# A change to a kernel

A Trainium2 kernel in raw Bass. Each change is traced through the code before it is run; then its result is given, and at the end why.

## The inputs

From the reference program:

~~~python
kernel_name = 'mk_gnn_resnorm_d4_gnn_r16_6ef9b5'
~~~

The reference program's inputs, by name, type and shape:

~~~text
x: float32 [3125, 512]
src: int32 [50000]
dst: int32 [50000]
edge_attr_4: float32 [50000, 4]
edge_weight: float32 [50000]
L0_gnn_W: float32 [512, 512]
L0_gnn_W_edge: float32 [4, 512]
L0_gnn_att_src: float32 [4, 128]
L0_gnn_att_dst: float32 [4, 128]
L0_gnn_att_edge: float32 [4, 128]
L0_gnn_bias: float32 [512]
L0_gnn_gamma: float32 [512]
L0_gnn_beta: float32 [512]
L1_gnn_W1: float32 [512, 256]
L1_gnn_b1: float32 [256]
L1_gnn_W2: float32 [256, 512]
L1_gnn_b2: float32 [512]
L2_gnn_W_self: float32 [512, 512]
L2_gnn_b_self: float32 [512]
L2_gnn_W_neigh: float32 [512, 512]
L2_gnn_b_neigh: float32 [512]
L3_gnn_weight: float32 [512, 512]
L3_gnn_bias: float32 [512]
~~~

## The kernel

This version passes the check below. Parts that the changes do not touch are left out, as marked.

~~~python
from contextlib import ExitStack
import concourse.bass as bass
from concourse import mybir
FP = mybir.dt.float32
I32 = mybir.dt.int32
BF = mybir.dt.bfloat16
ALU = mybir.AluOpType
ACT = mybir.ActivationFunctionType
AX = mybir.AxisListType
P = 128
N_NODES, F, HEADS, N_EDGES, HID = 3125, 512, 4, 50000, 256
C = F // HEADS
NT = -(-N_NODES // P)
NODES_PAD = NT * P
LAST_ROWS = N_NODES - (NT - 1) * P
BT = 8
G = 4
EC = -(-N_EDGES // (P * G)) * G
GROUPS = EC // G
EDGES_PAD = P * EC
NB = NT + 1
HOT_COLS, CNT_COLS, ROW_GROUPS, LOW_ROWS = 28, 14, 7, 98
ROW_EDGES = ROW_GROUPS * G * P
assert EC % HOT_COLS == 0 and EC % LOW_ROWS == 0 and EC % CNT_COLS == 0 and GROUPS % ROW_GROUPS == 0
PAIRS_USED = -(-N_EDGES // P) + NT
TILES = -(-PAIRS_USED // (4 * BT)) * 4 * BT
TILES_PAD = TILES + 3 * BT
SLOTS = P * EC
UNUSED = SLOTS + EDGES_PAD - N_EDGES
SPAN = 512
ROWS_T = SLOTS // SPAN
TAIL = (SLOTS - N_EDGES) // 2
assert TAIL * 2 == SLOTS - N_EDGES and TAIL <= P
assert SLOTS % SPAN == 0 and ROWS_T <= P
# ... lines 35 to 41 stand in the diff
BIG = 1e30
ACCW = F + 12
DEN, DEG, ABOVE = F, F + HEADS, F + HEADS + 1
ATT = 2 * HEADS + 1
SC_EACH = 7
TINY = 1e-30
class Chain:
    def __init__(self, eng, sem, base=0):
        self.eng, self.sem, self.base, self.n = eng, sem, base, 0
    def run(self, instruction):
        instruction.then_inc(self.sem, 1)
        self.n += 1
        self.eng.wait_ge(self.sem, self.base + self.n)
# ... lines 55 to 81 left out
def registers(nc, engine, table, row, j, low, high):
    _, values = nc.values_load_multi_w_load_instructions(
        table[row:row + 1, bass.ds(j, BT)], engines=[engine], min_val=low, max_val=high,
        skip_runtime_bounds_check_because="the numbers are clamped, or counts of tiles and pairs")
    return values
def at_least_one(eng, held, values):
    for to, value in zip(held, values):
        eng.reg_alu(to, value, 1, op=ALU.max)
# ... lines 90 to 93 left out
    def __init__(self, nc, name):
        self.nc, self.name, self.ctx, self.sems = nc, name, ExitStack(), []
# ... lines 96 to 102 left out
    def sb(self, name, shape, dt=FP):
        return self.ctx.enter_context(self.nc.sbuf_tensor(f"{self.name}_{name}", shape, dt))
    def ps(self, name, shape):
        return self.ctx.enter_context(self.nc.psum_tensor(f"{self.name}_{name}", shape, FP))
    def sem(self, name):
        self.sems.append(self.nc.alloc_semaphore(f"{self.name}_{name}"))
        return self.sems[-1]
class Lanes:
    def __init__(self, s, name, count):
        self.sems, self.used = [s.sem(f"{name}{i}") for i in range(count)], 0
    def next(self, eng):
        n = len(self.sems)
        sem = self.sems[self.used % n]
# ... lines 116 to 121 left out
        for i, sem in enumerate(self.sems[:self.used]):
            eng.wait_ge(sem, (self.used - i + n - 1) // n * 16)
def scatter_by_src(nc, s, first, groups, records, slots, table):
    row, rec = s.sb("sc_row", [P, 2, SC_EACH], I32), s.sb("sc_rec", [P, 2, SC_EACH, REC_SRC])
# ... lines 126 to 208 left out
            att, att_t = one.sb("att", [2 * HEADS, P]), one.sb("att_t", [P, 2, HEADS])
# ... lines 210 to 336 left out
                    def copy(step, to):
                        act.wait_ge(x_turned, step + 1)
                        act.copy(to, (p_had, p_h)[step % 2][:, :].rearrange("p (i n) -> p i n", i=F // P)).then_inc(x_copied, 1)
# ... lines 340 to 463 left out
            rows = two.sb("rows", [P, 2, 2, ROW_EDGES], BF)
# ... lines 465 to 678 left out
                    c.run(dve.tensor_copy(src_slots[:, :], slot_f[:, :]))
def selection(dve, k, sel, base, need, rows):
# ... lines 681 to 687 stand in the diff
        same, fall = s.sb("same", [R, SPAN + 1]), s.sb("fall", [R, SPAN + 1])
        up = s.sb("up", [P, P])
# ... lines 690 to 698 stand in the diff
        ends_f, ends_b = s.sb("ends_f", [2 * HEADS, 2 * R]), s.sb("ends_b", [HEADS, 2 * R])
        carry_f, carry_b = s.sb("carry_f", [2 * HEADS, R + 1]), s.sb("carry_b", [HEADS, R + 1])
# ... lines 701 to 712 stand in the diff
        p_tab = s.ps("p_tab", [P, F])
        p_t = [s.ps(f"p_t{i}", [P, F]) for i in range(4)]
        loaded, nodes_loaded, own, filled = (s.sem(n) for n in ("loaded", "nodes_loaded", "own", "filled"))
        before_row, flagged, next_row, scanned, ends_turned, ends_copied = (s.sem(n) for n in (
            "before_row", "flagged", "next_row", "scanned", "ends_turned", "ends_copied"))
        carried, carry_turned, carry_copied = (s.sem(n) for n in ("carried", "carry_turned", "carry_copied"))
        above_ready, below_ready, exped, turned, evicted = (s.sem(n) for n in (
# ... lines 720 to 727 stand in the diff
        scatters = background(s)
        with nc.Block() as block:
            @block.sync
            def _(sp):
                sp.dma_start(nt[:, :, :].rearrange("p r f -> p (r f)"),
                             node_rows[0:SLOTS, :].rearrange("(p r) f -> p (r f)", p=R)).then_inc(nodes_loaded, 16)
                sp.dma_start(zt[:, :, :].rearrange("p r f -> p (r f)"),
# ... lines 735 to 741 stand in the diff
            @block.tensor
            def _(pe):
# ... lines 744 to 755 left out
                def turn(c):
                    free(c)
                    for i in range(SPAN // P):
                        last = pe.transpose(p_t[c % 4][:, i * R:(i + 1) * R], channel(c)[:, i * P:(i + 1) * P], k.ident[0:R, 0:R])
                    last.then_inc(turned, 1)
                def spread(c, channel, counts):
                    free(c)
                    for i in range(SPAN // P):
# ... lines 764 to 782 stand in the diff
                pe.matmul(p_edge[0:R, 8:9], up[0:R, 0:R], same[:, 0:1], start=True, stop=True).then_inc(next_row, 1)
                pe.wait_ge(chosen, 1)
                spread(2, zt[:, :, R_LOCAL], True)
                pe.wait_ge(scanned, 1)
                pe.transpose(p_ends[0:2 * HEADS, 0:R], ahead[:, :, LAST], k.ident[0:R, 0:R])
                pe.transpose(p_ends[0:2 * HEADS, R:2 * R], kept_f[:, LAST:SPAN].broadcast_to([R, 2 * HEADS]), k.ident[0:R, 0:R])
                pe.transpose(p_ends[0:HEADS, 2 * R:3 * R], behind[:, :, 0], k.ident[0:R, 0:R])
                pe.transpose(p_ends[0:HEADS, 3 * R:4 * R], kept_b[:, 0:1].broadcast_to([R, HEADS]), k.ident[0:R, 0:R]).then_inc(
# ... lines 791 to 793 left out
                pe.transpose(p_carry[0:R, 2 * HEADS:3 * HEADS], carry_b[:, 1:R + 1], k.ident[0:HEADS, 0:HEADS]).then_inc(
# ... lines 795 to 806 left out
            def turned_rows(c):
                return p_t[c % 4][:, 0:SPAN // P * R].rearrange("p (i r) -> p i r", i=SPAN // P)
            @block.scalar
            def _(act):
# ... lines 811 to 821 stand in the diff
                act.wait_ge(carry_turned, 1)
                act.copy(carry[:, :], p_carry[0:R, 0:3 * HEADS]).then_inc(carry_copied, 1)
                for c in range(SEEN, EARLY):
                    evict(c, own_att, HEADS + 1 + c - SEEN).then_inc(evicted_act, 1)
                for h in range(HEADS):
                    act.wait_ge(below_ready, h + 1)
                    act.activation(high[:, h, :], low[:, h, :], ACT.Exp).then_inc(exped, 1)
            @block.vector
            def _(dve):
                c = Chain(dve, own)
                dve.scalar_tensor_tensor(up[:, :], k.columns[:, 0:P], 1.0, k.pf[:, :], ALU.add, ALU.is_equal).then_inc(constant, 1)
# ... lines 833 to 840 left out
                c.run(dve.tensor_scalar(frac[:, :], whole[:, 0, :], P - 1, None, ALU.bitwise_and))
                dve.tensor_copy(frac_f[:, :], frac[:, :])
                c.run(dve.tensor_scalar(whole[:, :, :], whole[:, :, :], 7, None, ALU.arith_shift_right))
                dve.tensor_copy(whole_f[:, :, :], whole[:, :, :])
# ... lines 845 to 875 stand in the diff
                dve.tensor_tensor(same[:, 0:1], zt[:, 0, R_DST:R_DST + 1], p_edge[0:R, 0:1], ALU.is_equal).then_inc(flagged, 1)
                dve.wait_ge(nodes_loaded, 16)
# ... lines 878 to 883 stand in the diff
                fall_f, fall_b = fall[:, 0:SPAN], fall[:, 1:SPAN + 1][:, ::-1]
                dve.tensor_tensor_scan(kept_f[:, :], fall_f, fall_f, 0.0, ALU.min, ALU.min)
                dve.tensor_tensor_scan(kept_b[:, ::-1], fall_b, fall_b, 0.0, ALU.min, ALU.min)
                for h in range(HEADS):
                    dve.tensor_tensor_scan(ahead[:, h, :], fall_f, top[:, h, :], MASKED, ALU.add, ALU.max)
# ... lines 889 to 894 stand in the diff
                                       MASKED, ALU.add, ALU.max).then_inc(carried, 1)
                dve.wait_ge(carry_copied, 1)
                for h in range(HEADS):
                    dve.scalar_tensor_tensor(behind[:, h, :], kept_b[:, :], carry[:, 2 * HEADS + h:2 * HEADS + h + 1],
                                             behind[:, h, :], ALU.add, ALU.max)
# ... lines 900 to 911 left out
                for h in range(HEADS):
                    dve.tensor_tensor(low[:, h, :], low[:, h, :], high[:, h, :], ALU.subtract).then_inc(below_ready, 1)
# ... lines 914 to 916 left out
                dve.tensor_copy(rec[:, 0:TILES, R_HEAD], p_t[(EARLY + 1) % 4][:, 0:TILES]).then_inc(evicted_dve, 1)
# ... lines 918 to 920 left out
def attention_sums(nc, k, rec, att, pairs, h_table, acc, h_all):
# ... lines 922 to 932 stand in the diff
        held = s.sem("held")
        other = rec[:, :, R_ROW].bitcast(I32)
# ... lines 935 to 939 left out
        with nc.Block() as block:
            @block.sync
            def _(sp):
# ... lines 943 to 946 left out
                with sp.Fori(0, TILES // BT) as i:
                    need = at_least_one(sp, least, registers(nc, mybir.EngineType.SP, pairs, T_NEED, i * BT, 1, EC))
                    for n in range(BT):
                        sp.wait_ge(weighed, need[n])
                        sp.sem_inc(arrived, 1)
                sp.wait_ge(held, 80)
            @block.gpsimd
            def _(pool):
                def half(g, h, more):
                    pool.wait_ge(indexed, g + (h + 1))
                    for n in range(BT):
# ... lines 958 to 965 stand in the diff
                least = [act.alloc_register(f"{s.name}_done{n}") for n in range(BT)]
                def stage(g, h):
                    act.copy(index[:, h % 2, :], col(other, g * BT + h * BT, BT)).then_inc(indexed, 1)
                def half(g, h, more):
                    done = at_least_one(act, least, registers(nc, mybir.EngineType.Activation, pairs, T_DONE,
                                                              g * BT + h * BT, 1, TILES + 2 * BT))
                    for n in range(BT):
                        if n == 2 and more:
# ... lines 974 to 986 stand in the diff
            def _(pe):
                pe.sem_inc(summed, 2 * BT)
                pe.sem_inc(added, RING)
                with pe.Fori(0, TILES // U) as i:
                    at = i * U
# ... lines 992 to 998 stand in the diff
                            pe.wait_ge(first_ready, i * (U // HOTS) + (r // HOTS + 1))
                        if r % 2 == 0:
                            pe.wait_ge(arrived, at + (r + 2))
                        pe.wait_ge(added, at + (r + 1))
# ... lines 1003 to 1006 left out
                        pe.matmul(part[r % RING][:, 0:C], hot_first[:, matrix, :],
                                  rows[:, bass.ds(place[n], 1), 0:C].rearrange("p o f -> p (o f)"),
                                  start=True, stop=True).then_inc(summed, 1)
            @block.vector
            def _(dve):
                def mark(j, n):
                    dve.tensor_tensor(hot[:, n:n + HOTS, :], k.columns[:, 0:P].unsqueeze(1).broadcast_to([P, HOTS, P]),
                                      rec[:, bass.ds(j, HOTS), R_LOCAL].unsqueeze(2).broadcast_to([P, HOTS, P]),
                                      ALU.is_equal).then_inc(hot_ready, 1)
# ... lines 1016 to 1022 left out
                with dve.Fori(0, TILES // U) as i:
                    at = i * U
# ... lines 1025 to 1038 left out
def batch_norm(nc, k, w, inp, acc, h_all, background):
    with Scope(nc, "bn") as s:
        gamma = s.sb("gamma", [P, F])
        rden, deg, has = s.sb("rden", [P, NT, HEADS]), s.sb("deg", [P, NT]), s.sb("has", [P, NT])
        most, least, self_weight = (s.sb(n, [P, NT, HEADS]) for n in ("most", "least", "self_weight"))
# ... lines 1044 to 1046 left out
        loaded, own, ready, summed, centred = (s.sem(n) for n in ("loaded", "own", "ready", "summed", "centred"))
        squared, added, rooted, asked = s.sem("squared"), s.sem("added"), s.sem("rooted"), s.sem("asked")
        under, exped, weighed, own_scaled = (s.sem(n) for n in ("under", "exped", "weighed", "own_scaled"))
        GROUP = 5
        with nc.Block() as block:
# ... lines 1052 to 1087 left out
            def _(dve):
# ... lines 1089 to 1119 left out
                for g in range(0, NT, GROUP):
                    here = acc[:, g:g + GROUP, 0:F]
# ... lines 1122 to 1127 left out
def load_records(nc, k, name, source, rec, pairs):
    R = ROWS_T
    with Scope(nc, name) as s:
        zt = s.sb("zt", [R, SPAN, REC_SRC])
        numbers, minus = s.sb("numbers", [T_NEED + 1, TILES_PAD]), s.sb("minus", [1, P])
        base, sel = s.sb("base", [P, SPAN // P]), s.sb("sel", [R, SPAN // P, TILES])
        p_need, p_row = s.ps("p_need", [P, F]), s.ps("p_row", [P, F])
        p_weight, p_local = s.ps("p_weight", [P, F]), s.ps("p_local", [P, F])
        loaded, told, spread, chosen, turned, filled, copied = (s.sem(n) for n in (
            "loaded", "told", "spread", "chosen", "turned", "filled", "copied"))
        with nc.Block() as block:
# ... lines 1139 to 1143 left out
            def _(pool):
                pool.memset(rec[:, TILES:TILES_PAD, R_LOCAL], -1.0).then_inc(filled, 1)
            @block.vector
            def _(dve):
                dve.memset(minus[:, :], -float(P))
# ... lines 1149 to 1155 stand in the diff
                selection(dve, k, sel, base, p_need[0:R, 0:TILES], R).then_inc(chosen, 1)
            @block.tensor
            def _(pe):
                pe.wait_ge(told, 1)
# ... lines 1160 to 1166 left out
                pe.wait_ge(chosen, 1)
# ... lines 1168 to 1172 left out
            def _(act):
# ... lines 1174 to 1178 left out
                act.copy(rec[:, 0:EC, R_W].rearrange("p (r i) -> p i r", i=SPAN // P), tiles(p_weight))
                act.wait_ge(turned, 3)
                act.copy(rec[:, 0:TILES, R_LOCAL], p_local[:, 0:TILES]).then_inc(copied, 1)
# ... lines 1182 to 1192 stand in the diff
        other = rec[:, :, R_ROW].bitcast(I32)
        fetched = s.sem("fetched")
# ... lines 1195 to 1199 left out
        with nc.Block() as block:
            @block.sync
            def _(sp):
                for to, of in fetch:
                    sp.dma_start(to, of).then_inc(fetched, 16)
                held = [sp.alloc_register(f"{s.name}_need{n}") for n in range(BT)]
                with sp.Fori(0, TILES // BT) as i:
                    need = at_least_one(sp, held, registers(nc, mybir.EngineType.SP, pairs, T_NEED, i * BT, 1, EC))
# ... lines 1208 to 1213 left out
            def _(act):
                held = [act.alloc_register(f"{s.name}_done{n}") for n in range(BT)]
                def stage(g, h):
                    act.copy(index[:, h % 2, :], col(other, g * BT + h * BT, BT)).then_inc(indexed, 1)
                def half(g, h, more):
                    done = at_least_one(act, held, registers(nc, mybir.EngineType.Activation, pairs, T_DONE,
                                                             g * BT + h * BT, 1, TILES + 2 * BT))
                    for n in range(BT):
                        if n == 2 and more:
# ... lines 1223 to 1232 stand in the diff
            def _(pool):
                def half(g, h, more):
                    pool.wait_ge(indexed, g + (h + 1))
                    for n in range(BT):
# ... lines 1237 to 1244 stand in the diff
                def mark(j, n):
                    dve.tensor_tensor(hot[:, n:n + HOTS, :], k.columns[:, 0:P].unsqueeze(1).broadcast_to([P, HOTS, P]),
                                      rec[:, bass.ds(j, HOTS), R_LOCAL].unsqueeze(2).broadcast_to([P, HOTS, P]),
                                      ALU.is_equal).then_inc(hot_ready, 1)
                if clear:
                    dve.memset(acc[:, :, 0:width], 0.0).then_inc(cleared, 1)
                    dve.wait_ge(cleared, 1)
                mark(0, 0)
                with dve.Fori(0, TILES // BT // 2) as i:
                    g = i * 2
                    for h in range(2):
                        tile = node_tiles(nc, mybir.EngineType.DVE, pairs, g * BT + h * BT)
                        for n in range(BT):
                            u = h * BT + n
                            if n % HOTS == 0:
                                dve.wait_ge(summed, g * BT + (u + 2 * BT))
                                mark(g * BT + (u + HOTS), (n + HOTS) % (2 * HOTS))
                            if n % 2 == 0:
                                dve.wait_ge(summed, g * BT + (u + 2 * BT + 2))
                            dve.wait_ge(added, g * BT + (u + RING))
                            here = acc[:, bass.ds(tile[n], 1), 0:width]
# ... lines 1266 to 1268 left out
            def _(pe):
                pe.sem_inc(summed, 2 * BT)
                pe.sem_inc(added, RING)
# ... lines 1272 to 1278 stand in the diff
                                pe.wait_ge(hot_ready, g * 2 + (u // HOTS + 1))
# ... lines 1280 to 1282 left out
                            pe.matmul(part[u % RING][:, 0:width], hot[:, u % (2 * HOTS), :],
                                      rows[:, bass.ds(place[n], 1), :].rearrange("p o f -> p (o f)"),
                                      start=True, stop=True).then_inc(summed, 1)
def node_pass(nc, k, s, kt, constants, weights, banks, loads, read_in, stores, operand, prepare,
              finish, roots=(), polish=None, background=None, follow_up=None):
    s.a_t = s.sb("a_t", [P, 2, kt * P])
    p_t = [s.ps(f"p_t{i}", [P, kt * P]) for i in range(2)]
# ... lines 1290 to 1330 left out
                def run(t, q):
                    if i == 0:
                        dve.wait_ge(multiplied, t + 3)
                        dve.wait_ge(finished, t + 1)
                    else:
                        dve.wait_ge(rooted[i - 1], t + 1)
                    if i == read_in and n_loads:
                        dve.wait_ge(loaded[q], uses4(t, q, 16 * n_loads))
                    if polish is None:
                        output_free(dve, t, q)
                    c = Chain(dve, own[i], t * finish[i][1])
                    finish[i][0](dve, c, t, q).then_inc(done[i], 1)
                    assert c.n == finish[i][1]
# ... lines 1344 to 1382 left out
            def copy(t, q):
                act.wait_ge(turned, t + 5)
                act.wait_ge(multiplied, t + 1)
                act.copy(s.a_t[:, q % 2, :], p_t[q % 2][:, :]).then_inc(copied, 1)
            def root(i):
                def run(t, q):
                    act.wait_ge(done[i], t + 5)
                    roots[i](act, q).then_inc(rooted[i], 1)
# ... lines 1391 to 1400 left out
class FollowUp:
    def __init__(self, k, s, width, weight, source, made, offset):
        self.k, self.weight, self.source, self.made, self.offset = k, weight, source, made, offset
        self.a_t = s.sb("fu_a_t", [P, 2, F])
        self.p_t = [s.ps(f"fu_p_t{i}", [P, F]) for i in range(2)]
        self.banks = [s.ps(f"fu_bank{i}", [P, width]) for i in range(2)]
        self.turned, self.copied, self.multiplied, self.used = (
            s.sem("fu_" + n) for n in ("turned", "copied", "multiplied", "used"))
    def begin(self, pe):
        for sem, n in ((self.turned, 4), (self.used, 4), (self.copied, 2), (self.multiplied, 2)):
# ... lines 1411 to 1420 left out
    def copy(self, act, t, q):
        act.wait_ge(self.turned, t + 5)
        act.wait_ge(self.multiplied, t + 1)
        act.copy(self.a_t[:, q % 2, :], self.p_t[q % 2][:, :]).then_inc(self.copied, 1)
# ... lines 1425 to 1434 left out
class Norm:
    MOMENTS, FACTORS = 1, 1
    def __init__(self, k, s):
        self.k = k
        self.st, self.mv = s.sb("ln_st", [P, 6]), s.sb("ln_mv", [P, 4, 2])
        self.passed = s.sem("ln_passed")
        self.std, self.rstd, self.shift = s.sb("ln_std", [P, 4]), s.sb("ln_rstd", [P, 4]), s.sb("ln_shift", [P, 4])
    def moments(self, dve, c, y, q):
        c.run(dve.bn_stats(self.st[:, :], y))
        dve.sem_inc(self.passed, 1)
# ... lines 1445 to 1447 left out
    def factors(self, dve, c, t, q):
        rstd = self.rstd[:, q:q + 1]
        c.run(dve.reciprocal(rstd, self.std[:, q:q + 1]))
        return dve.tensor_scalar(self.shift[:, q:q + 1], self.mv[:, q, 0:1], rstd, -1.0, ALU.mult, ALU.mult)
    def apply(self, act, y, out, q):
# ... lines 1453 to 1459 stand in the diff
        scaled = s.sb("scaled", [P, 4, F])
# ... lines 1461 to 1463 left out
        stored = [s.sem(f"stored{q}") for q in range(4)]
# ... lines 1465 to 1470 stand in the diff
                sp.dma_start(beta[:, :], inp["beta"].partition_broadcast(P)).then_inc(constant, 16)
                sp.dma_start(w1[:, :, :], inp["W1"].rearrange("(t p) n -> p t n", p=P)).then_inc(constant, 16)
                for sem in (added, applied):
                    sp.sem_inc(sem, 4)
                for q in range(4):
                    sp.sem_inc(stored[q], 16)
                def load(t, q):
                    sp.wait_ge(added, t + 1)
                    sp.dma_start(x[:, q, :], rows_of(x0, t)).then_inc(loaded[q], 16)
                def store_x1(t, q):
                    sp.wait_ge(applied, t + 5)
                    sp.dma_start(rows_of(x1, t), out[:, q, :]).then_inc(stored[q], 16)
                def store_table(t, q):
                    sp.wait_ge(product.used, t + 5)
                    sp.dma_start(rows_of(table, t), acc[:, bass.ds(t, 1), 0:HID]).then_inc(landed, 16)
# ... lines 1486 to 1489 left out
            block.gpsimd(background(s))
# ... lines 1491 to 1500 stand in the diff
                    dve.wait_ge(loaded[q], uses4(t, q, 16))
                    dve.wait_ge(applied, t + 1)
                    dve.tensor_tensor(x[:, q, :], x[:, q, :], beta[:, :], ALU.add)
                    dve.tensor_tensor(y[:, q, :], here, w.bn_scale[:, :], ALU.mult).then_inc(biased, 1)
# ... lines 1505 to 1514 left out
            def _(act):
# ... lines 1516 to 1522 left out
                def scale(t, q):
                    act.wait_ge(applied, t + 5)
                    product.slot_free(act, t)
                    act.activation(scaled[:, q, :], out[:, q, :], ACT.Copy, scale=col(w.dinv, t)).then_inc(made, 1)
# ... lines 1527 to 1532 stand in the diff
        hid = s.sb("hid", [P, 4, HID])
        biased, scaled, stored = (s.sem(n) for n in ("biased", "scaled", "stored"))
        with nc.Block() as block:
            @block.sync
            def _(sp):
                def store(t, q):
                    sp.wait_ge(scaled, t + 1)
                    sp.dma_start(rows_of(table, t), acc[:, bass.ds(t, 1), 0:HID]).then_inc(stored, 16)
# ... lines 1541 to 1553 left out
def gcn_output(nc, k, w, w2, b2, w_self, b_self, x1, x2, self_part, acc, background):
    with Scope(nc, "n3") as s:
# ... lines 1556 to 1561 left out
        banks = [s.ps(f"bank{i}", [P, F]) for i in range(2)]
        def prepare(act, t, q):
            return act.activation(a[:, q, :].unsqueeze(1), acc[:, bass.ds(t, 1), 0:HID], ACT.Copy,
                                  scale=col(w.dinv, t))
        def product(dve, c, t, q):
            here = y[:, q, :]
# ... lines 1568 to 1596 left out
        banks = [s.ps(f"bank{i}", [P, F]) for i in range(2)]
# ... lines 1598 to 1610 left out
def conv_output(nc, k, w3, b3, x3, result, acc):
    with Scope(nc, "n5") as s:
# ... lines 1613 to 1616 left out
        banks = [s.ps(f"bank{i}", [P, F]) for i in range(2)]
        def prepare(act, t, q):
            return act.copy(a[:, q, :].unsqueeze(1), acc[:, bass.ds(t, 1), 0:F])
        def finish(dve, c, t, q):
            here = y[:, q, :]
# ... lines 1622 to 1624 left out
        def store(t, q):
            rows = P if not isinstance(t, int) or t < NT - 1 else LAST_ROWS
# ... lines 1627 to 1631 left out
def build(nc, inp, result):
    class Held:
        pass
    def dram(name, shape, dt=FP):
        return nc.dram_tensor(name, shape, dt).ap()
    by_dst, by_src = dram("edges_by_dst", [UNUSED, REC]), dram("edges_by_src", [UNUSED, REC_SRC])
    node_rows, low_rows = dram("node_rows", [UNUSED + NODES_PAD, REC]), dram("low_rows", [2, EDGES_PAD], BF)
    h_table = dram("h_table", [NODES_PAD, F])
    x1_w1, scaled_hid = dram("x1_scaled_w1", [NODES_PAD, HID]), dram("hidden_scaled", [NODES_PAD, HID])
    x0 = inp["x"]
    x1, x2, x3 = (dram(n, [NODES_PAD, F]) for n in ("x1", "x2", "x3"))
    with Scope(nc, "k") as held:
        k, w = Held(), Held()
        k.ident, k.before = held.sb("ident", [P, P]), held.sb("before", [P, P])
        k.ident_b, k.shift, k.pf = held.sb("ident_b", [P, P], BF), held.sb("shift", [P, P]), held.sb("pf", [P, P])
        k.ones, k.last_rows = held.sb("ones", [P, P]), held.sb("last_rows", [P, P])
        k.columns = held.sb("columns", [P, TILES_PAD])
        k.eps_ln, k.eps_bn = held.sb("eps_ln", [P, 1]), held.sb("eps_bn", [P, 1])
        w.node_logit = held.sb("node_logit", [P, NT * 2 * HEADS])
        w.node_rec, w.node_row = held.sb("node_rec", [P, NT, REC]), held.sb("node_row", [P, NT], I32)
        w.bn_scale = held.sb("bn_scale", [P, F])
# ... lines 1653 to 1658 stand in the diff
        acc = held.sb("acc", [P, NT + 1, ACCW])
        shares = (4, 4, 10, 2, 20, 16)
        assert sum(shares) * SC_EACH == EC
        behind = [lambda s, first=sum(shares[:i]), groups=groups: scatter_by_src(
# ... lines 1663 to 1673 stand in the diff
        def bias(scope, name, width):
            to = scope.sb(name, [P, width])
            return to, (to[:, :], inp[name].partition_broadcast(P))
# ... lines 1677 to 1701 left out
def kernel(x, src, dst, edge_attr_4, edge_weight, L0_gnn_W, L0_gnn_W_edge, L0_gnn_att_src, L0_gnn_att_dst,
# ... lines 1703 to 1709 left out
    inp = {name: nc.dram_tensor("in_" + name, a.shape, mybir.dt.from_np(a.dtype), kind="ExternalInput").ap()
# ... lines 1711 to 1727 left out
    def rows(name):
        return np.ascontiguousarray(np.asarray(a[name]))
# ... lines 1730 to 1741 left out
~~~

## The check

Each version is built for the chip and then run in the instruction-level simulator with its race detector on. The run must end, and the outputs must be finite and agree with the reference within bounds. A version can fail by a data race, a semaphore race, a deadlock, NaN or inf, wrong values, a read of memory that it has not written, or a refusal by the build. The simulator fills memory that was never written with NaN and refuses most reads of bytes that still belong to an earlier tile.

## Change 1, to the kernel above

~~~diff
--- before.py
+++ after.py
@@ -35,7 +35,7 @@
 REC, REC_SRC = 8, 4
 R_LOCAL, R_OTHER, R_W, R_DST, R_EA = 0, 1, 2, 3, 4
 R_HEAD, R_ROW = 1, 3
-LAG = 3
+LAG = BT
 T_NODES, T_NEED, T_PLACE, T_DONE = 0, 32, 64, 96
 NEG_SLOPE, EPS_BN, EPS_LN, EPS_DEN, EPS_NORM = 0.2, 1e-5, 1e-5, 1e-16, 1e-12
 MASKED = -1e30
@@ -681,7 +681,42 @@
     for i in range(SPAN // P):
         last = dve.tensor_scalar(sel[:, i, :], need, base[0:rows, i:i + 1], None, ALU.is_equal)
     return last
-def attention_weights(nc, k, w, by_dst, node_rows, rec, att, acc, dst_table, src_table, background):
+class PairTable:
+    def __init__(self, k, s, w, key, table, banks, marks, need, place):
+        self.k, self.w, self.here, self.table = k, w, slice(key, key + 1), table
+        self.banks, self.marks, self.need, self.place = banks, marks, need, place
+        self.marked, self.summed, self.needed, self.told, self.placing = (
+            s.sem("pt_" + n) for n in ("marked", "summed", "needed", "told", "placing"))
+    def mark(self, dve):
+        at, pair = self.k.columns[0:NT, :], self.w.pair
+        upto, some, less, late = (pair[:, i, self.here] for i in range(4))
+        dve.tensor_scalar(self.marks[0][:, 0:TILES], at[:, 0:TILES], upto, None, ALU.is_ge)
+        dve.tensor_scalar(self.marks[1][:, 0:TILES], at[:, 0:TILES], upto, less, ALU.is_ge, ALU.mult)
+        dve.tensor_scalar(self.marks[2][:, 0:EC], at[:, 0:EC], late, some, ALU.is_ge, ALU.mult).then_inc(self.marked, 1)
+    def sums(self, pe):
+        pe.wait_ge(self.marked, 1)
+        for i, width, first in ((1, TILES, 1), (0, TILES, None), (2, EC, 2 * BT + 1 - LAG)):
+            last = pe.matmul(self.banks[i][:, 0:width], self.k.ones[0:NT, :], self.marks[i][:, 0:width],
+                             start=True, stop=first is None)
+            if first is not None:
+                last = pe.matmul(self.banks[i][:, 0:width], self.k.ones[0:1, :], self.k.columns[0:1, first:first + width],
+                                 start=False, stop=True)
+            last.then_inc(self.summed, 1)
+    def needs(self, dve):
+        dve.wait_ge(self.summed, 1)
+        dve.tensor_scalar(self.need, self.banks[1][0:ROWS_T, 0:TILES], float(EC), None, ALU.min).then_inc(self.needed, 1)
+    def rows(self, act):
+        act.wait_ge(self.needed, 1)
+        act.copy(self.table[T_NEED:T_NEED + 1, 0:TILES], self.need[T_NEED:T_NEED + 1, :])
+        act.wait_ge(self.summed, 3)
+        act.copy(self.table[T_NODES:T_NODES + 1, 0:TILES], self.banks[0][T_NODES:T_NODES + 1, 0:TILES])
+        act.copy(self.table[T_DONE:T_DONE + 1, 0:EC], self.banks[2][T_DONE:T_DONE + 1, 0:EC]).then_inc(self.told, 1)
+    def places(self, dve):
+        dve.wait_ge(self.needed, 1)
+        dve.tensor_scalar(self.place, self.need[T_PLACE:T_PLACE + 1, :], float(2 * BT - 1), None, ALU.add).then_inc(self.placing, 1)
+        dve.wait_ge(self.placing, 1)
+        return dve.tensor_scalar(self.table[T_PLACE:T_PLACE + 1, 0:TILES], self.place, 2 * BT - 1, None, ALU.bitwise_and)
+def attention_weights(nc, k, w, by_dst, node_rows, rec, att, acc, dst_table, background):
     R, LAST = ROWS_T, SPAN - 1
     with Scope(nc, "mx") as s:
         zt, nt = s.sb("zt", [R, SPAN, REC]), s.sb("nt", [R, SPAN, REC])
@@ -690,9 +725,8 @@
         top = s.sb("top", [R, HEADS, SPAN])
         ends, whole, frac = s.sb("ends", [NT, 2]), s.sb("whole", [NT, 3, 2], I32), s.sb("frac", [NT, 2], I32)
         whole_f, frac_f, some = s.sb("whole_f", [NT, 3, 2]), s.sb("frac_f", [NT, 2]), s.sb("some", [NT, 2])
-        late = s.sb("late", [NT, 2])
-        number, upto = s.sb("number", [NT, 2]), s.sb("upto", [NT, 2])
-        passed, minus = s.sb("passed", [NT, 2, TILES_PAD]), s.sb("minus", [NT, P])
+        number = s.sb("number", [NT, 2])
+        passed, minus = s.sb("passed", [NT, TILES]), s.sb("minus", [NT, P])
         base, sel = s.sb("base", [P, SPAN // P]), s.sb("sel", [R, SPAN // P, TILES])
         ahead, behind = s.sb("ahead", [R, 2 * HEADS, SPAN]), s.sb("behind", [R, HEADS, SPAN])
         kept_f, kept_b = s.sb("kept_f", [R, SPAN]), s.sb("kept_b", [R, SPAN])
@@ -701,12 +735,6 @@
         carry = s.sb("carry", [R, 3 * HEADS])
         most, above = s.sb("most", [R, HEADS, SPAN]), s.sb("above", [R, HEADS, SPAN])
         low, high = top, s.sb("high", [R, HEADS, SPAN])
-        def need(key, rows=slice(0, R)):
-            return most[rows, key, 0:TILES_PAD]
-        def place(key, rows=slice(0, R)):
-            return most[rows, 2 + key, 0:TILES_PAD].bitcast(I32)
-        def marks(i, key):
-            return passed[:, key, :] if i == 0 else high[0:NT, (i - 1) * 2 + key, 0:TILES_PAD]
         p_edge = s.ps("p_edge", [P, F])
         p_ends = s.ps("p_ends", [P, F])
         p_carry = s.ps("p_carry", [P, F])
@@ -720,8 +748,9 @@
             "above_ready", "below_ready", "exped", "turned", "evicted"))
         evicted_act, evicted_dve = s.sem("evicted_act"), s.sem("evicted_dve")
         constant = s.sem("constant")
-        numbered, ranked, marked, summed, tabled, chosen = (s.sem(n) for n in (
-            "numbered", "ranked", "marked", "summed", "tabled", "chosen"))
+        numbered, ranked, chosen = (s.sem(n) for n in ("numbered", "ranked", "chosen"))
+        pairs = PairTable(k, s, w, 0, dst_table, (p_tab, p_ends, p_carry), (passed, high[0:NT, 0, :], high[0:NT, 1, :]),
+                          most[:, 0, 0:TILES], most[T_PLACE:T_PLACE + 1, 1, 0:TILES].bitcast(I32))
         SEEN = 3
         EARLY = SEEN + HEADS
         own_att = att[:, 1:1 + EC, :]
@@ -735,7 +764,6 @@
                              by_dst[0:SLOTS, :].rearrange("(p r) f -> p (r f)", p=R)).then_inc(loaded, 16)
             @block.gpsimd
             def _(pool):
-                pool.memset(acc[:, :, :], 0.0).then_inc(filled, 1)
                 pool.memset(rec[:, TILES:TILES_PAD, R_HEAD], 0.0)
                 pool.memset(rec[:, TILES:TILES_PAD, R_LOCAL], -1.0).then_inc(filled, 1)
                 scatters(pool)
@@ -764,19 +792,14 @@
                         last = pe.matmul(p_t[c % 4][:, 0:TILES], channel[:, i * P:(i + 1) * P], sel[:, i, :],
                                          start=(i == 0), stop=(i == SPAN // P - 1 and not counts))
                     if counts:
-                        last = pe.matmul(p_t[c % 4][:, 0:TILES], minus[:, :], passed[:, 0, 0:TILES], start=False, stop=True)
+                        last = pe.matmul(p_t[c % 4][:, 0:TILES], minus[:, :], passed[:, :], start=False, stop=True)
                     last.then_inc(turned, 1)
                 pe.wait_ge(numbered, 1)
                 pe.matmul(p_tab[0:NT, 0:2], k.before[0:NT, 0:NT], number[:, :], start=True, stop=True).then_inc(ranked, 1)
-                pe.wait_ge(marked, 1)
-                for key, banks in enumerate(((p_tab, p_ends, p_carry), p_t)):
-                    for i in range(3):
-                        last = pe.matmul(banks[i][:, 0:TILES_PAD], k.ones[0:NT, :], marks(i, key), start=True, stop=True)
-                    last.then_inc(summed, 1)
+                pairs.sums(pe)
                 pe.wait_ge(loaded, 16)
                 pe.matmul(p_edge[0:R, 0:1], k.shift[0:R, 0:R], zt[:, LAST, R_DST:R_DST + 1],
                           start=True, stop=True).then_inc(before_row, 1)
-                pe.wait_ge(tabled, 2)
                 for c in range(2):
                     turn(c)
                 pe.wait_ge(flagged, 1)
@@ -811,11 +834,14 @@
                 def evict(c, to, at):
                     act.wait_ge(turned, c + 1)
                     return act.copy(tiles(to, at), turned_rows(c))
+                pairs.rows(act)
                 evict(0, rec[:, 0:EC, :].bitcast(I32), R_ROW).then_inc(evicted_act, 1)
                 evict(1, own_att, HEADS)
                 act.copy(tiles(rec[:, 0:EC, :], R_W), turned_rows(1)).then_inc(evicted_act, 1)
                 act.wait_ge(turned, 3)
                 act.copy(rec[:, 0:TILES, R_LOCAL], p_t[2][:, 0:TILES]).then_inc(evicted_act, 1)
+                act.activation(acc[:, :, :], k.ones[:, 0:1].unsqueeze(2).broadcast_to([P, NT + 1, ACCW]), ACT.Copy,
+                               scale=0.0).then_inc(filled, 1)
                 act.wait_ge(ends_turned, 1)
                 act.copy(ends_f[:, :], p_ends[0:2 * HEADS, 0:2 * R])
                 act.copy(ends_b[:, :], p_ends[0:HEADS, 2 * R:4 * R]).then_inc(ends_copied, 1)
@@ -845,31 +871,16 @@
                 c.run(dve.tensor_scalar(some[:, :], w.counts[:, :], 0.0, None, ALU.is_gt))
                 c.run(dve.scalar_tensor_tensor(number[:, :], whole_f[:, 1, :], 1.0, whole_f[:, 2, :], ALU.add, ALU.subtract))
                 dve.tensor_tensor(number[:, :], number[:, :], some[:, :], ALU.mult).then_inc(numbered, 1)
-                dve.tensor_scalar(late[:, :], whole_f[:, 0, :], float(LAG), None, ALU.add)
-                c.run(dve.scalar_tensor_tensor(some[:, :], frac_f[:, :], 0.0, some[:, :], ALU.is_gt, ALU.mult))
+                dve.tensor_scalar(w.pair[:, 3, :], whole_f[:, 0, :], float(LAG), None, ALU.add)
+                dve.scalar_tensor_tensor(w.pair[:, 2, :], frac_f[:, :], 0.0, some[:, :], ALU.is_gt, ALU.mult)
+                c.run(dve.scalar_tensor_tensor(w.pair[:, 1, :], frac_f[:, :], 0.0, some[:, :], ALU.is_gt, ALU.mult))
+                dve.tensor_scalar(w.pair[:, 2, :], w.pair[:, 2, :], -1.0, None, ALU.mult)
                 dve.scalar_tensor_tensor(base[:, :], k.pf[:, 0:SPAN // P], float(SPAN // P), k.columns[:, 1:1 + SPAN // P],
                                          ALU.mult, ALU.add)
                 dve.wait_ge(numbered, 1)
                 dve.wait_ge(ranked, 1)
-                c.run(dve.tensor_tensor(upto[:, :], number[:, :], p_tab[0:NT, 0:2], ALU.add))
-                for key in range(2):
-                    at, here = k.columns[0:NT, :], slice(key, key + 1)
-                    dve.tensor_scalar(marks(0, key), at, upto[:, here], None, ALU.is_ge)
-                    dve.tensor_scalar(marks(1, key), at, upto[:, here], some[:, here], ALU.is_ge, ALU.mult)
-                    last = dve.tensor_scalar(marks(2, key), at, late[:, here], some[:, here], ALU.is_ge, ALU.mult)
-                last.then_inc(marked, 1)
-                for key, (table, banks) in enumerate(((dst_table, (p_tab, p_ends, p_carry)), (src_table, p_t))):
-                    dve.wait_ge(summed, key + 1)
-                    c.run(dve.scalar_tensor_tensor(need(key), k.columns[0:R, :], 1.0, banks[1][0:R, 0:TILES_PAD], ALU.add, ALU.subtract))
-                    c.run(dve.tensor_scalar(need(key), need(key), float(EC), None, ALU.min))
-                    mine, there = slice(T_NEED, T_NEED + 1), slice(T_PLACE, T_PLACE + 1)
-                    dve.tensor_copy(table[T_NODES:T_NODES + 1, :], banks[0][T_NODES:T_NODES + 1, 0:TILES_PAD])
-                    dve.tensor_copy(table[mine, :], need(key, mine))
-                    c.run(dve.tensor_scalar(place(key), need(key), float(BT - 1), None, ALU.add))
-                    dve.tensor_scalar(table[there, :], place(key, there), BT - 1, None, ALU.bitwise_and)
-                    dve.scalar_tensor_tensor(table[T_DONE:T_DONE + 1, :], k.columns[T_DONE:T_DONE + 1, :], float(2 * BT + 1 - LAG),
-                                             banks[2][T_DONE:T_DONE + 1, 0:TILES_PAD], ALU.add, ALU.add).then_inc(tabled, 1)
-                selection(dve, k, sel, base, most[:, 0, 0:TILES], R).then_inc(chosen, 1)
+                c.run(dve.tensor_tensor(w.pair[:, 0, :], number[:, :], p_tab[0:NT, 0:2], ALU.add))
+                pairs.mark(dve)
                 dve.wait_ge(loaded, 16)
                 dve.tensor_tensor(same[:, 1:SPAN], zt[:, 1:SPAN, R_DST], zt[:, 0:LAST, R_DST], ALU.is_equal)
                 dve.wait_ge(before_row, 1)
@@ -878,6 +889,9 @@
                 own_z = nt[:, :, HEADS:2 * HEADS].rearrange("p s h -> p h s")
                 edge_z = zt[:, :, R_EA:R_EA + HEADS].rearrange("p s h -> p h s")
                 c.run(dve.tensor_tensor(top[:, :, :], edge_z, own_z, ALU.max))
+                pairs.needs(dve)
+                dve.wait_ge(pairs.needed, 1)
+                selection(dve, k, sel, base, pairs.need, R).then_inc(chosen, 1)
                 dve.wait_ge(next_row, 1)
                 c.run(dve.tensor_copy(same[:, SPAN:SPAN + 1], p_edge[0:R, 8:9]))
                 c.run(dve.tensor_scalar(fall[:, :], same[:, :], 1.0, BIG, ALU.subtract, ALU.mult))
@@ -889,6 +903,7 @@
                     dve.tensor_tensor_scan(ahead[:, HEADS + h, :], fall_f, nt[:, :, h], MASKED, ALU.add, ALU.max)
                     last = dve.tensor_tensor_scan(behind[:, h, ::-1], fall_b, top[:, h, ::-1], MASKED, ALU.add, ALU.max)
                 last.then_inc(scanned, 1)
+                pairs.places(dve)
                 dve.wait_ge(ends_copied, 1)
                 dve.tensor_tensor_scan(carry_f[:, 1:R + 1], ends_f[:, R:2 * R], ends_f[:, 0:R], MASKED, ALU.add, ALU.max)
                 dve.tensor_tensor_scan(carry_b[:, 0:R][:, ::-1], ends_b[:, R:2 * R][:, ::-1], ends_b[:, 0:R][:, ::-1],
@@ -922,11 +937,11 @@
     RING, HOTS, HALVES = 4, 4, EC // BT
     U = 2 * BT
     with Scope(nc, "at") as s:
-        rows = s.sb("rows", [P, BT, F])
+        rows = s.sb("rows", [P, 2 * BT, F])
         index = s.sb("index", [P, 2, BT], I32)
         hot, hot_first = s.sb("hot", [P, 2 * HOTS, P]), s.sb("hot_first", [P, 2 * HOTS, P])
         part = [s.ps(f"part{i}", [P, 2 * F]) for i in range(RING)]
-        gathered = [s.sem(f"gathered{n}") for n in range(BT)]
+        gathered = [s.sem(f"gathered{n}") for n in range(2 * BT)]
         granted, indexed, freed = s.sem("granted"), s.sem("indexed"), s.sem("freed")
         hot_ready, first_ready = s.sem("hot_ready"), s.sem("first_ready")
         weighed, arrived, summed, added = (s.sem(n) for n in ("weighed", "arrived", "summed", "added"))
@@ -958,8 +973,8 @@
                         pool.wait_ge(freed, g * BT + (h * BT + n + 1))
                         pool.sem_inc(granted, 1)
                         pool.indirect_dma_start(
-                            rows[:, n, :], None, h_table,
-                            bass.IndirectOffsetOnAxis(index[:, h, n:n + 1], 0)).then_inc(gathered[n], 16)
+                            rows[:, h * BT + n, :], None, h_table,
+                            bass.IndirectOffsetOnAxis(index[:, h, n:n + 1], 0)).then_inc(gathered[h * BT + n], 16)
                 halves(pool, half)
             @block.scalar
             def _(act):
@@ -974,13 +989,13 @@
                             stage(g, h + 1)
                         act.wait_ge(summed, done[n])
                         act.sem_inc(freed, 1)
-                        act.wait_ge(gathered[n], g * 16 + (h + 1) * 16)
+                        act.wait_ge(gathered[h * BT + n], g * 8 + 16)
                         for hd in range(1, HEADS):
-                            head = rows[:, n, hd * C:(hd + 1) * C]
+                            head = rows[:, h * BT + n, hd * C:(hd + 1) * C]
                             last = act.activation(head, head, ACT.Copy,
                                                   scale=att[:, bass.ds(g * BT + (h * BT + n + 1), 1), hd])
                         last.then_inc(weighed, 1)
-                act.sem_inc(freed, BT - LAG)
+                act.sem_inc(freed, 2 * BT - LAG)
                 stage(0, 0)
                 halves(act, half)
             @block.tensor
@@ -992,7 +1007,7 @@
                     for r in range(U):
                         n, matrix = r % BT, r % (2 * HOTS)
                         if n == 0:
-                            place = registers(nc, mybir.EngineType.PE, pairs, T_PLACE, at + r, 0, BT - 1)
+                            place = registers(nc, mybir.EngineType.PE, pairs, T_PLACE, at + r, 0, 2 * BT - 1)
                             own = registers(nc, mybir.EngineType.PE, pairs, T_NEED, at + r, 1, EC)
                         if r % HOTS == 0:
                             pe.wait_ge(hot_ready, i * (U // HOTS) + (r // HOTS + 1))
@@ -1149,7 +1164,7 @@
                 dve.scalar_tensor_tensor(base[:, :], k.pf[:, 0:SPAN // P], float(SPAN // P), k.columns[:, 1:1 + SPAN // P],
                                          ALU.mult, ALU.add)
                 for row in (T_NODES, T_NEED):
-                    last = dve.tensor_copy(numbers[row:row + 1, :], pairs[row:row + 1, :])
+                    last = dve.tensor_copy(numbers[row:row + 1, 0:TILES], pairs[row:row + 1, 0:TILES])
                 last.then_inc(told, 1)
                 dve.wait_ge(told, 1)
                 dve.wait_ge(spread, 1)
@@ -1182,11 +1197,11 @@
 def aggregate(nc, k, name, rec, pairs, table, width, acc, clear, fetch=()):
     RING, HOTS, HALVES = 8, 4, EC // BT
     with Scope(nc, name) as s:
-        rows = s.sb("rows", [P, BT, width])
+        rows = s.sb("rows", [P, 2 * BT, width])
         index = s.sb("index", [P, 2, BT], I32)
         hot = s.sb("hot", [P, 2 * HOTS, P])
         part = [s.ps(f"part{i}", [P, F]) for i in range(RING)]
-        gathered = [s.sem(f"gathered{n}") for n in range(BT)]
+        gathered = [s.sem(f"gathered{n}") for n in range(2 * BT)]
         indexed, granted, freed = s.sem("indexed"), s.sem("granted"), s.sem("freed")
         weighed, arrived, hot_ready = s.sem("weighed"), s.sem("arrived"), s.sem("hot_ready")
         summed, added, cleared = s.sem("summed"), s.sem("added"), s.sem("cleared")
@@ -1223,10 +1238,10 @@
                             stage(g, h + 1)
                         act.wait_ge(summed, done[n])
                         act.sem_inc(freed, 1)
-                        act.wait_ge(gathered[n], g * 16 + (h + 1) * 16)
-                        act.activation(rows[:, n, :], rows[:, n, :], ACT.Copy,
+                        act.wait_ge(gathered[h * BT + n], g * 8 + 16)
+                        act.activation(rows[:, h * BT + n, :], rows[:, h * BT + n, :], ACT.Copy,
                                        scale=col(rec[:, :, R_W], g * BT + (h * BT + n))).then_inc(weighed, 1)
-                act.sem_inc(freed, BT - LAG)
+                act.sem_inc(freed, 2 * BT - LAG)
                 stage(0, 0)
                 halves(act, half)
             @block.gpsimd
@@ -1237,8 +1252,8 @@
                         pool.wait_ge(freed, g * BT + (h * BT + n + 1))
                         pool.sem_inc(granted, 1)
                         pool.indirect_dma_start(
-                            rows[:, n, :], None, table,
-                            bass.IndirectOffsetOnAxis(index[:, h, n:n + 1], 0)).then_inc(gathered[n], 16)
+                            rows[:, h * BT + n, :], None, table,
+                            bass.IndirectOffsetOnAxis(index[:, h, n:n + 1], 0)).then_inc(gathered[h * BT + n], 16)
                 halves(pool, half)
             @block.vector
             def _(dve):
@@ -1272,7 +1287,7 @@
                 with pe.Fori(0, TILES // BT // 2) as i:
                     g = i * 2
                     for h in range(2):
-                        place = registers(nc, mybir.EngineType.PE, pairs, T_PLACE, g * BT + h * BT, 0, BT - 1)
+                        place = registers(nc, mybir.EngineType.PE, pairs, T_PLACE, g * BT + h * BT, 0, 2 * BT - 1)
                         for n in range(BT):
                             u = h * BT + n
                             if n % HOTS == 0:
@@ -1453,7 +1468,7 @@
         return act.activation(out, y, ACT.Identity, bias=self.shift[:, q:q + 1], scale=self.rstd[:, q:q + 1])
 def rows_of(table, t):
     return table[bass.ds(t * P, P), :]
-def gat_output(nc, k, w, inp, x0, x1, table, acc, background):
+def gat_output(nc, k, w, inp, x0, x1, table, acc, src_table, background):
     with Scope(nc, "n1") as s:
         beta, w1 = s.sb("beta", [P, F]), s.sb("w1", [P, F // P, HID])
         x, y, out = s.sb("x", [P, 4, F]), s.sb("y", [P, 4, F]), s.sb("out", [P, 4, F])
@@ -1465,6 +1480,9 @@
         own, own_f, biased, added, rooted, normed, applied, made = (
             s.sem(n) for n in ("own", "own_f", "biased", "added", "rooted", "normed", "applied", "made"))
         product = FollowUp(k, s, HID, w1, lambda i, q: scaled[:, q, i * P:(i + 1) * P], made, 0)
+        marks, need = s.sb("marks", [NT, 3, TILES]), s.sb("need", [ROWS_T, TILES])
+        pairs = PairTable(k, s, w, 1, src_table, [s.ps(f"p_tab{i}", [P, F]) for i in range(3)],
+                          [marks[:, i, :] for i in range(3)], need[:, :], s.sb("place", [P, TILES], I32)[T_PLACE:T_PLACE + 1, :])
         with nc.Block() as block:
             @block.sync
             def _(sp):
@@ -1491,10 +1509,14 @@
             @block.tensor
             def _(pe):
                 product.begin(pe)
+                pairs.sums(pe)
                 pe.wait_ge(constant, 32)
                 in_turn(pe, (lambda t, q: product.turn(pe, t, q), -2), (lambda t, q: product.multiply(pe, t, q), -3))
             @block.vector
             def _(dve):
+                pairs.mark(dve)
+                pairs.needs(dve)
+                pairs.places(dve)
                 dve.wait_ge(constant, 32)
                 def bias(t, q):
                     here = acc[:, bass.ds(t, 1), 0:F].rearrange("p o f -> p (o f)")
@@ -1527,6 +1549,7 @@
                 def take(t, q):
                     act.copy(acc[:, bass.ds(t, 1), 0:HID], product.product(act, t, q).unsqueeze(1)).then_inc(
                         product.used, 1)
+                pairs.rows(act)
                 in_turn(act, (root, 0), (apply, -1), (scale, -2), (lambda t, q: product.copy(act, t, q), -3), (take, -4))
 def gcn_hidden(nc, w, b1, table, acc, background):
     with Scope(nc, "n2") as s:
@@ -1653,6 +1676,7 @@
         w.dinv, w.rdeg = held.sb("dinv", [P, NT]), held.sb("rdeg", [P, NT])
         dst_pairs, src_pairs = (held.sb(n, [P, TILES_PAD], I32) for n in ("dst_pairs", "src_pairs"))
         w.counts, w.starts = held.sb("counts", [NT, 2]), held.sb("starts", [NT, 2])
+        w.pair = held.sb("pair", [NT, 4, 2])
         src_records, src_slots = held.sb("src_records", [P, EC, REC_SRC]), held.sb("src_slots", [P, EC], I32)
         front(nc, k, w, inp, h_table, by_dst, node_rows, by_src, low_rows, src_records, src_slots)
         rec = held.sb("rec", [P, TILES_PAD, REC_SRC])
@@ -1663,11 +1687,11 @@
             nc, s, first, groups, src_records, src_slots, by_src) for i, groups in enumerate(shares)]
         with Scope(nc, "gat") as gat:
             att = gat.sb("att", [P, 1 + EC, ATT])
-            attention_weights(nc, k, w, by_dst, node_rows, rec, att, acc, dst_pairs, src_pairs, behind[0])
+            attention_weights(nc, k, w, by_dst, node_rows, rec, att, acc, dst_pairs, behind[0])
             h_all = gat.sb("h_all", [P, NT, F])
             attention_sums(nc, k, rec, att, dst_pairs, h_table, acc, h_all)
             batch_norm(nc, k, w, inp, acc, h_all, behind[1])
-        gat_output(nc, k, w, inp, x0, x1, x1_w1, acc, behind[2])
+        gat_output(nc, k, w, inp, x0, x1, x1_w1, acc, src_pairs, behind[2])
         def weight(scope, name, source, rows, width):
             to = scope.sb(name, [P, rows // P, width])
             return to, (to[:, :, :], inp[source].rearrange("(t p) n -> p t n", p=P))
~~~

### Trace

1. Hunks in order.
- `LAG` goes from 3 to `BT` = 8.
- New `PairTable`: semaphores `marked`, `summed`, `needed`, `told`, `placing`; writes table columns `0:TILES` or `0:EC`.
- `attention_weights`: `late` and `upto` move into `w.pair`; banks `(p_tab, p_ends, p_carry)`; marks in `passed`, `high[0:NT,0]`, `high[0:NT,1]`; need in `most[:,0]`, place in `most[64,1]`.
- The Pool memset of `acc` goes; an ACT `Copy` with `scale=0.0` increments `filled` instead.
- PE: `pairs.sums`; `pe.wait_ge(tabled, 2)` goes.
- DVE: `w.pair` rows, `mark`, then `needs`, `selection` and `places` later.
- `attention_sums`, `aggregate`: ring of 16 rows and 16 `gathered` semaphores, `freed` starts at 8, mask 15.
- `load_records` copies only `0:TILES`.
- `gat_output` builds the src table, with three new PSUM tensors.

2. Constants. EC = ceil(50000/512)·4 = 392. PAIRS_USED = 391+25 = 416, TILES = 416, TILES_PAD = 440, R = 50176/512 = 98. `first` = 17−8 = 9 reads `columns[0, 9:401]`; `first` = 1 reads `1:417`; both lie inside 440. Widths 416 and 392 fit a 512-column bank.

3. Are unwritten table columns read? T_DONE is read at `g*BT+h*BT` over `halves`, HALVES = 49, so the last column is 391, inside `0:EC`. T_NEED and T_PLACE are read over `TILES // BT` trips, up to column 415. `load_records` is narrowed to match. The body of `node_tiles` and lines 1025 to 1038 and 1160 to 1166 are left out.

4. Values. Bank 1 = Σ(−some·mark) + j+1, equal to the old `columns + 1 − bank1`. Bank 2 = Σ + j + 9, the old form with the new LAG. Each group starts with `start=True` and adds in the same bank. `summed` counts 1 after bank 1, 2 after bank 0, 3 after bank 2; `needs` waits for 1 and `rows` for 3, which match.

5. Ring. Gather of tile j waits `freed ≥ j+1`. `freed` starts at 8 and gains one per ACT step, so it needs step j−8 to have passed `summed ≥ done[j−8]`. done[m] = m+9+#(late ≤ m), and `summed` starts at 16, so the pairs of tiles up to m−8 = j−16 are summed. That is the previous holder of slot j mod 16. `gathered` target: g=0 gives 16, g=2 gives 32, g=48 gives 400 (25 uses of h=0 slots). Place = (need+15)&15 = (need−1) mod 16, and tile j = need−1 sits in `h*BT+n` = j mod 16.

6. `w.pair` on DVE. Row 2 is written without an increment, and row 1 is written by the next instruction under `c.run`. The wait follows that later instruction. The Trainium skill, "VectorE: DVE Perf Modes", states that a semaphore removes the stale read, and the wait on that later instruction is one, so the negation of row 2 is covered. `mark` follows `c.run(... w.pair[:, 0, :] ...)`, which covers the negation in the same way.

7. `p_tab`. PE writes ranks; DVE reads them in `c.run` before `mark` increments `marked`; PE overwrites after `pe.wait_ge(self.marked, 1)`. Ordered.

8. The removed `tabled` wait guarded `p_t`, which no longer holds tables here. It also guarded `p_ends` and `p_carry`, now read as follows.
- `p_ends` (bank 1): read by `needs` on DVE, overwritten by PE after `pe.wait_ge(scanned, 1)`; DVE waits `pairs.needed` before the scans. Closed.
- `p_carry` (bank 2): ACT reads partition 96, columns `0:392`, in `rows`. PE later transposes into `p_carry[0:R, ...]`, which includes partition 96. The chain: ACT's `ends_copied` increment sits on a later ACT instruction; DVE waits `ends_copied`, then increments `carried`; PE's wait before the transposes is in lines left out, and the passing code needs `carried` there to read `carry_b`. The read precedes the `ends_copied` copy on ACT's queue, with several copies between them. The Trainium skill, "PSUM — Partial Sum Buffer", calls that queue strict FIFO.

9. `high` as marks. PE reads them before `summed` reaches 3; ACT waits for that in `rows` before its `Exp` writes to `high`. A DVE write to `high` in lines 900 to 911 would follow `carry_copied`, which is later on ACT. Covered.

10. `most[:,0]` as need. ACT reads row 32 in `rows`; DVE's later use of `most` follows `dve.wait_ge(carry_copied, 1)`, an ACT increment after `rows`. `places` writes `most[64,1]` as int32, waits `placing`, and reads it back. No wait follows that last read, but the scans and the `carry_copied` wait come before `most` is reused. `places` starts both operands at partition 64.

11. Deadlock? ACT `rows` waits `needed`. DVE reaches `needs` after `loaded`, `before_row` and `nodes_loaded`. PE gives `before_row` after `sums`, which needs only `marked`. `turn(0)` and `turn(1)` call `free(c)`, whose body is left out; with four `p_t` banks these are first uses. PE then waits `flagged`, gives `next_row`, and waits `chosen`; DVE gives `flagged`, then `chosen`, then waits `next_row`. No cycle.

12. `acc` clearing. `0·ones` = 0 over 26×524 = 13624 elements, under the 64K SBUF free limit in the Trainium skill, "ScalarE: Activation LUTs". `filled` still totals 2, one from Pool and one from ACT. Can a wait for 1 be met by either? Both old increments came from Pool in order, `acc` first. A `filled ≥ 1` wait would now be ambiguous. The printed code shows no such wait.

13. `gat_output` PSUM. `FollowUp` holds two `p_t` of [P,512] (one bank each) and two banks of [P,256]: at most 4 banks. Three more make 7 of 8; lines 1461 to 1463 are left out. The `product` steps use other banks than the table's.

14. `gat_output` order. DVE: `mark`, `needs` (waits `summed`), `places`. PE: `sums` waits `marked`. ACT: `rows` before its loop. The chain is acyclic. `w.pair[:, :, 1]` was written in `attention_weights`, where each write covers both keys. `src_pairs` has a printed reader in `load_records`; the calls in lines 1677 to 1701 are left out. `told` has no printed wait, so the table reaches its readers through the block end.

15. SBUF. In `attention_sums`, `rows` grows from 16 to 32 KiB beside `acc` (54,496 B), `h_all` (51,200 B), `att` (14,148 B), `rec` (7,040 B), src records and slots (7,840 B) and `hot` pair (8,192 B): about 175.7 KB, plus the shown held constants of about 12 KB, under 208 KiB. `gat_output` adds about 8.3 KB. The `mx` scope shrinks. Each gather scope takes eight more semaphores.

16. Weighing. No printed line shows a certain fault. Counts, ring arithmetic and table values agree. The riskiest new access is ACT's read of `p_carry` against PE's later transpose. It is closed through `ends_copied` and `dve.wait_ge(ends_copied, 1)` before `carried`. The remaining risks are an unseen wait on `filled` and unseen allocations. The forecast is a pass.

Verdict before the run: it passes the check (chance of passing: 66 in 100).

### Result

The version passed the check. It also gave the right result on a Trainium2 chip.

## Why change 1 passed

A near version read memory that it had not written, or went out of bounds:

~~~text
RuntimeError: Attempt to read data for sbuf tensor k_src_pairs (id: 23) accessed memory that's partially uninitialized
~~~

From that version to this one:

~~~diff
--- before.py
+++ after.py
@@ -1165,5 +1165,5 @@
                                          ALU.mult, ALU.add)
                 for row in (T_NODES, T_NEED):
-                    last = dve.tensor_copy(numbers[row:row + 1, :], pairs[row:row + 1, :])
+                    last = dve.tensor_copy(numbers[row:row + 1, 0:TILES], pairs[row:row + 1, 0:TILES])
                 last.then_inc(told, 1)
                 dve.wait_ge(told, 1)
~~~

`PairTable` fills less of each pair table than the loop it replaces. The old code wrote whole rows of `TILES_PAD` = 440 columns. The new `rows` and `places` write `self.table[T_NODES:T_NODES + 1, 0:TILES]`, the T_NEED and T_PLACE rows over the same 416 columns, and T_DONE over `0:EC` = 392. Columns 416 to 439 of the T_NODES and T_NEED rows have no printed writer any more.

The rule comes from the code and the message: every reader must stay inside the written columns. The printed register loops do, reaching column 415 for T_NEED and T_PLACE. The reader that did not was the copy in `load_records`, and the change narrows it to `dve.tensor_copy(numbers[row:row + 1, 0:TILES], pairs[row:row + 1, 0:TILES])`.

The near version kept `pairs[row:row + 1, :]`, a 440-column read covering 24 unwritten columns, and stopped with "k_src_pairs (id: 23) accessed memory that's partially uninitialized". The message names the tensor, not the instruction; this copy is the only difference between the two versions. In the kernel before the change the full-width read was safe because `dve.tensor_copy(table[mine, :], need(key, mine))` and its T_NODES neighbour wrote all 440 columns. Whether the wide copy would harm a chip run: not run.

The trace in hindsight. Step 3 decided it: it compared written with read columns and found `load_records` narrowed. Left-out lines carried step 3 (`halves`, `node_tiles`), step 8 (PE's wait on `carried`), steps 9 and 10 (DVE's use of `high` and `most`), step 11 (`free`), step 12 (whether anything waits on `filled`), step 13 (unseen PSUM allocations) and step 14 (block end, readers of `src_pairs`). Step 6 extended the skill page's measured read-after-write cases to this pair. The build and run settle the question of a `filled` wait, the PSUM and SBUF totals and the absence of a cycle for these inputs; the chip run also gave the right result.

To carry over. When a change narrows the columns that a table's writers fill (here `TILES_PAD` to `TILES` or `EC`), list every reader of that table in every function, whole-row `:` copies included, and compare its last column with the written range of that row.
